# A change to a kernel

A Trainium2 kernel in Tile for eight cores. Each change is traced through the code before it is run; then its result is given, and at the end why.

## The inputs

From the reference program:

~~~python
kernel_name = 'mk_prb_d2_jaxref_r4_bbaa24'
~~~

The reference program's inputs, by name, type and shape, before any split over the cores:

~~~text
L0_attn_hidden_states: bfloat16 [16, 512, 256]
L0_attn_qkv_w: bfloat16 [768, 256]
L0_attn_q_norm_w: bfloat16 [256]
L0_attn_k_norm_w: bfloat16 [256]
L0_attn_lr_proj_w: bfloat16 [12, 256]
L0_attn_lr_proj_b: bfloat16 [12]
L0_attn_w0: bfloat16 [4, 128, 64]
L0_attn_w1: bfloat16 [4, 64, 128]
L0_attn_w2: bfloat16 [4, 128, 64]
L0_ffn_centroids: bfloat16 [16, 256]
L0_ffn_expert_biases: bfloat16 [16]
L0_ffn_Wr: bfloat16 [16, 256, 256]
L0_ffn_br: bfloat16 [16, 256]
L0_ffn_Ws: bfloat16 [2, 256, 256]
L0_ffn_bs: bfloat16 [2, 256]
L1_attn_gamma: bfloat16 [256]
L1_attn_w_qkv: bfloat16 [256, 3072]
L1_attn_w_out: bfloat16 [1024, 256]
L1_ffn_weight: bfloat16 [256, 256]
L1_ffn_alpha: bfloat16 [1]
L1_ffn_bias: bfloat16 [256]
~~~

## The kernel

This version passes the check below. Parts that the changes do not touch are left out, as marked.

~~~python
import concourse.bass as bass
import concourse.tile as tile
from concourse import mybir
from concourse.libnrt import PhysicalAddress, get_dma_mask_from_physical, logical_to_physical_core_id
from concourse.masks import make_identity
FP32 = mybir.dt.float32
F16 = mybir.dt.float16
BF16 = mybir.dt.bfloat16
ACT = mybir.ActivationFunctionType
ALU = mybir.AluOpType
AX = mybir.AxisListType
NB = 2
S = 512
D = 256
NT = S // 128
NE = 16
NH = 16
NP = NH // 2
def input_shard_spec():
    return {"L0_attn_hidden_states": (("core_a", "core_b", "hbm"), None, None)}
def kernel(tc, ins, outs):
    nc = tc.nc
    with nc.allow_low_precision(reason="fp16 activations"), nc.allow_non_contiguous_dma(reason="small weights"):
        _body(tc, nc, ins, outs)
def _body(tc, nc, ins, outs):
    V, G, A, T = nc.vector, nc.gpsimd, nc.scalar, nc.tensor
# ... lines 27 to 29 left out
    with ExitStack() as es:
        wp = es.enter_context(tc.sbuf_pool(name="weights", bufs=1))
        sb = es.enter_context(tc.sbuf_pool(name="work", bufs=1))
        ps = es.enter_context(tc.psum_pool(name="psum", bufs=1))
        dr = es.enter_context(tc.tile_pool(name="dram", bufs=2, space=bass.MemoryType.DRAM))
        def bank(tag, shape=(128, 512), dt=FP32):
            n = {"s": 4, "sm": 2, "acc": 2}[tag]
            return ps.tile(list(shape), dt, name="ps_" + tag, tag=tag, bufs=n)
        def small():
            return bank("sm")
        def small16():
            return bank("sm", (128, 1024), F16)
        xs = []
        for b in range(NB):
            xt = sb.tile([128, NT, D], BF16, name=f"xin{b}")
            nc.scalar.dma_start(out=xt[:], in_=x_in[b].rearrange("(t p) d -> p t d", p=128))
            xs.append(xt)
        def bcast(ap, n):
            return ap[:].rearrange("(o n) -> o n", o=1).to_broadcast([128, n])
        ebias = wp.tile([128, NE], BF16, name="ebias")
        nc.gpsimd.dma_start(out=ebias[:], in_=bcast(ins["L0_ffn_expert_biases"], NE))
        qnw = wp.tile([128, D], BF16, name="qnw")
        nc.gpsimd.dma_start(out=qnw[:], in_=bcast(ins["L0_attn_q_norm_w"], D))
        alpha = wp.tile([128, 1], BF16, name="alpha")
        nc.gpsimd.dma_start(out=alpha[:], in_=bcast(ins["L1_ffn_alpha"], 1))
        gam = wp.tile([128, 2], BF16, name="gam")
        nc.gpsimd.dma_start(out=gam[:], in_=ins["L1_attn_gamma"].rearrange("(k p) -> p k", p=128))
        brp = wp.tile([128, D], BF16, name="brp")
# ... lines 58 to 60 left out
        fbias = wp.tile([1, D], BF16, name="fbias")
        nc.gpsimd.dma_start(out=fbias[:], in_=ins["L1_ffn_bias"][:].rearrange("(o n) -> o n", o=1))
        cT = wp.tile([128, 2, NE], BF16, name="cT")
        nc.sync.dma_start_transpose(out=cT[:], in_=ins["L0_ffn_centroids"][:, :])
        wqT = wp.tile([128, 2, D], BF16, name="wqT")
        nc.sync.dma_start_transpose(out=wqT[:], in_=ins["L0_attn_qkv_w"][0:D, :])
        w02 = wp.tile([128, 2, 4, 64], BF16, name="w02")
        nc.scalar.dma_start(out=w02[:, 0], in_=ins["L0_attn_w0"].rearrange("h c d -> c h d"))
        nc.scalar.dma_start(out=w02[:, 1], in_=ins["L0_attn_w2"].rearrange("h c d -> c h d"))
        w1T = wp.tile([128, 1, 256], BF16, name="w1T")
        nc.sync.dma_start_transpose(out=w1T[:], in_=ins["L0_attn_w1"].rearrange("h o k -> (h o) k"))
        wsT = wp.tile([128, 2, 2 * D], BF16, name="wsT")
# ... lines 73 to 75 left out
        for c in range(2):
            w = sb.tile([128, 2, 8 * D], BF16, name=f"wrT{c}", tag="wrT", bufs=2)
            for j in range(2):
                nc.sync.dma_start_transpose(out=w[:, :, j * 1024:(j + 1) * 1024],
                                            in_=wr_rows[c * 2048 + j * 1024:c * 2048 + (j + 1) * 1024, :])
            wrT.append(w)
        identf = wp.tile([128, 128], F16, name="identf")
        make_identity(nc, identf[:])
        identb = wp.tile([128, 128], BF16, name="identb")
        V.tensor_copy(identb[:], identf[:])
        ones_r = wp.tile([1, 128], BF16, name="ones_r")
        V.memset(ones_r[:], 1.0)
        gz = [wp.tile([128, NT, 128], F16, name=f"gz{b}") for b in range(NB)]
        for b in range(NB):
            G.memset(gz[b][:], 0.0)
            G.memset(gz[b][:, :, 16:18], 0.5)
        epst = wp.tile([128, 2], FP32, name="epst")
        V.memset(epst[:, 0:1], 1e-5)
        V.memset(epst[:, 1:2], 1e-6)
        half = wp.tile([128, 2], FP32, name="half")
        V.memset(half[:], -0.5)
        ws = wp.tile([128, 2, D], F16, name="ws")
        wqs = wp.tile([128, 2, D], F16, name="wqs")
        w02T = wp.tile([128, 2, 2, 128], BF16, name="w02T")
        def setup0():
            V.tensor_tensor(out=wqs[:], in0=wqT[:], in1=qnw[:].unsqueeze(1).to_broadcast([128, 2, D]), op=ALU.mult)
            pst = bank("sm", (128, 2, 2, 128), BF16)
            for w in range(2):
                for p in range(2):
                    T.transpose(pst[:, w, p, :], w02[:, w, 2 * p:2 * p + 2, :].rearrange("p h d -> p (h d)"),
                                identb[:])
            A.activation(w02T[:], pst[:], ACT.Copy)
            wsum = sb.tile([128, 2, D], FP32, name="wsum", tag="sq", bufs=1)
            G.tensor_tensor(out=wsum[:], in0=wsT[:, :, 0:D], in1=wsT[:, :, D:2 * D], op=ALU.add)
            G.tensor_scalar(ws[:], wsum[:], 0.5, 0.0, op0=ALU.mult, op1=ALU.add)
        wqkv = wp.tile([128, 2, 3 * 1024], F16, name="wqkv")
        wo = wp.tile([128, 8, D], BF16, name="wo")
        wff = wp.tile([128, 2, D], BF16, name="wff")
        vaug = [wp.tile([128, NT, NH, 65], F16, name=f"vaug{b}") for b in range(NB)]
        def load1():
            raws = []
            for c in range(3):
                raw = sb.tile([128, 2, 1024], BF16, name="wraw", tag="pt", bufs=4)
                nc.sync.dma_start(out=raw[:], in_=ins["L1_attn_w_qkv"].rearrange("(k p) n -> p k n", p=128)
                                  [:, :, c * 1024:(c + 1) * 1024])
                raws.append(raw)
            return raws
        def load2():
            wfT = sb.tile([128, 2, D], BF16, name="wfT", tag="pt", bufs=4)
            nc.sync.dma_start_transpose(out=wfT[:], in_=ins["L1_ffn_weight"][:, :])
            nc.sync.dma_start(out=wo[:], in_=ins["L1_attn_w_out"].rearrange("(k p) n -> p k n", p=128))
            return wfT
        def setup1(raws, wfT):
            gam1 = wp.tile([128, 2, 2], FP32, name="gam1")
            G.tensor_scalar(gam1[:, 0, :], gam[:], 1.0, 1.0, op0=ALU.add, op1=ALU.mult)
            G.tensor_scalar(gam1[:, 1, :], gam[:], 1.0, 0.125, op0=ALU.add, op1=ALU.mult)
            yield
            for c in range(3):
                for k in range(2):
                    G.tensor_scalar(wqkv[:, k, c * 1024:(c + 1) * 1024], raws[c][:, k, :],
                                    gam1[:, 1 if c == 0 else 0, k:k + 1], 0.0, op0=ALU.mult, op1=ALU.add)
                    yield
            for b in range(NB):
                G.memset(vaug[b][:, :, :, 64:65], 1.0)
            ones_c = wp.tile([128, 128], FP32, name="ones_c")
            G.memset(ones_c[:], 1.0)
            alphaf = wp.tile([128, 1], FP32, name="alphaf")
            G.tensor_copy(alphaf[:], alpha[:])
            yield
            wabs = wp.tile([128, 1], FP32, name="wabs")
            wab = sb.tile([128, 2, D], BF16, name="wab", tag="tpn", bufs=2)
            A.activation(wab[:], wfT[:], ACT.Abs, accum_out=wabs[:])
            pd = small()
            T.matmul(pd[:, 0:1], lhsT=ones_c[:], rhs=wabs[:], start=True, stop=True)
            dl = wp.tile([128, 2], FP32, name="dl")
            V.tensor_scalar(dl[:, 0:1], pd[:, 0:1], 1.0 / (D * D), 0.7, op0=ALU.mult, op1=ALU.mult)
            V.tensor_scalar(dl[:, 1:2], dl[:, 0:1], -1.0, None, op0=ALU.mult)
            yield
            tp = sb.tile([128, 2, D], BF16, name="tp", tag="tpn", bufs=2)
            tn = sb.tile([128, 2, D], BF16, name="tn", tag="tpn", bufs=2)
            V.tensor_scalar(tp[:], wfT[:], dl[:, 0:1], alphaf[:], op0=ALU.is_gt, op1=ALU.mult)
            V.tensor_scalar(tn[:], wfT[:], dl[:, 1:2], alphaf[:], op0=ALU.is_lt, op1=ALU.mult)
            V.tensor_tensor(out=wff[:], in0=tp[:], in1=tn[:], op=ALU.subtract)
        def tr_pe(dst, src, eng):
            ptt = small16()
            v = ptt[:].rearrange("p (k s) -> p k s", k=2)
            for k in range(2):
                for t in range(NT):
                    T.transpose(v[:, k, t * 128:(t + 1) * 128], src[:, t, k * 128:(k + 1) * 128], identf[:])
            if eng is A:
                A.activation(dst[:], v, ACT.Copy)
            else:
                V.tensor_copy(dst[:], v)
        def tr_dma(dst, src):
            nc.sync.dma_start_transpose(out=dst[:], in_=src[:].rearrange("p t s -> p (t s)"))
        class St:
            pass
        sts = [St() for _ in range(NB)]
        junk = wp.tile([128, 8], FP32, name="junk")
        def table(c, func, src):
            A.activation(junk[:, c:c + 1], src, func, scale=0.0)
        table(0, ACT.Sqrt, epst[:, 0:1])
        def stat(name, shape):
            return sb.tile(list(shape), FP32, name=name, tag=name, bufs=2)
        def l0_ln(b):
            z, x = sts[b], xs[b]
            st = stat("st", (128, NT, 6))
            mv = stat("mv", (128, NT, 2))
            rstd = stat("rstd", (128, NT))
            for t in range(NT):
                V.bn_stats(st[:, t, :], x[:, t, :])
                V.bn_aggr(mv[:, t, :], st[:, t, :])
            A.activation(rstd[:], mv[:, :, 1], ACT.Sqrt, bias=epst[:, 0:1])
            if b == 1:
                table(1, ACT.Exp, rstd[:, 0:1])
            V.reciprocal(rstd[:], rstd[:])
            yield
            xn = sb.tile([128, NT, D], F16, name="xn", tag="h2", bufs=4)
            for t in range(NT):
                V.tensor_scalar(xn[:, t, :], x[:, t, :], mv[:, t, 0:1], rstd[:, t:t + 1],
                                op0=ALU.subtract, op1=ALU.mult)
            r1 = stat("r1", (128, NT))
            nmr = stat("nmr", (128, NT))
            V.tensor_scalar(r1[:], rstd[:], 1.0, None, op0=ALU.add)
            V.scalar_tensor_tensor(nmr[:], mv[:, :, 0], -1.0, rstd[:], op0=ALU.mult, op1=ALU.mult)
            z.x1 = sb.tile([128, NT, D], FP32, name="x1", tag="x1", bufs=2)
            for t in range(NT):
                G.tensor_scalar(z.x1[:, t, :], x[:, t, :], r1[:, t:t + 1], nmr[:, t:t + 1],
                                op0=ALU.mult, op1=ALU.add)
            z.xnT = sb.tile([128, 2, S], F16, name="xnT", tag="xnT", bufs=2)
            tr_pe(z.xnT, xn, A if b else V)
            yield
        def l0_router(b):
            z = sts[b]
            xnT = z.xnT
            pr = small()
            prv = pr[:, 0:NT * NE].rearrange("p (t e) -> p t e", t=NT)
            for t in range(NT):
                for k in range(2):
                    T.matmul(prv[:, t, :], lhsT=xnT[:, k, t * 128:(t + 1) * 128], rhs=cT[:, k, :],
                             start=(k == 0), stop=(k == 1))
            def eb(ap):
                return ap[:].unsqueeze(2).to_broadcast([128, NT, NE])
            sh3 = (128, NT, NE)
            sc = stat("sc", sh3)
            V.tensor_tensor(out=sc[:], in0=prv, in1=ebias[:].unsqueeze(1).to_broadcast([128, NT, NE]), op=ALU.add)
            m1 = stat("m1", (128, NT))
            V.tensor_reduce(out=m1[:], in_=sc[:], axis=AX.X, op=ALU.max)
            sd = stat("sd", sh3)
            V.tensor_tensor(out=sd[:], in0=sc[:], in1=eb(m1), op=ALU.subtract)
            ex = stat("ex", sh3)
            A.activation(ex[:], sd[:], ACT.Exp)
            if b == 1:
                table(2, ACT.Sqrt, ex[:, 0, 0:1])
            s2 = stat("s2", sh3)
            V.tensor_scalar(s2[:], sd[:], 0.0, -1e30, op0=ALU.is_ge, op1=ALU.mult)
            V.tensor_tensor(out=s2[:], in0=s2[:], in1=sd[:], op=ALU.add)
            m2 = stat("m2", (128, NT))
            V.tensor_reduce(out=m2[:], in_=s2[:], axis=AX.X, op=ALU.max)
            mask = stat("mask", sh3)
            V.tensor_tensor(out=mask[:], in0=sd[:], in1=eb(m2), op=ALU.is_ge)
            sm = stat("smx", (128, NT))
            V.tensor_reduce(out=sm[:], in_=ex[:], axis=AX.X, op=ALU.add)
            V.reciprocal(sm[:], sm[:])
            V.tensor_tensor(out=ex[:], in0=ex[:], in1=mask[:], op=ALU.mult)
            V.tensor_tensor(out=gz[b][:, :, 0:NE], in0=ex[:], in1=eb(sm), op=ALU.mult)
            yield
            pg = small16()
            for t in range(NT):
                T.transpose(pg[:, t * 128:(t + 1) * 128], gz[b][:, t, :], identf[:])
            z.gT = sb.tile([128, S], F16, name="gT", tag="gT", bufs=2)
            A.activation(z.gT[:], pg[:, 0:S], ACT.Copy)
            gd = dr.tile([NE, S], F16, name="gd", tag="gd")
            nc.sync.dma_start(out=gd[:], in_=z.gT[0:NE, :])
            z.gbs = [None] if b == 0 else []
            for c in range(len(z.gbs), 4):
                gb = sb.tile([128, 4, S], F16, name="gb", tag="gb", bufs=4)
                src = gd[c * 4:(c + 1) * 4, :].rearrange("e s -> (e s)").rearrange("(o n) -> o n", o=1)
                nc.sync.dma_start(out=gb[:].rearrange("p e s -> p (e s)"), in_=src.to_broadcast([128, 4 * S]))
                z.gbs.append(gb)
            yield
        def l0_q(b):
            z = sts[b]
            xnT = z.xnT
            ss = stat("ss", (128, NT))
            sh = stat("sh", (128, NT, 4))
            sqd = sb.tile([128, D], BF16, name="sqd", tag="sqd", bufs=2)
            qh = sb.tile([128, NT, D], F16, name="qh", tag="h2", bufs=4)
            sq = sb.tile([128, NT, D], FP32, name="sq", tag="sq", bufs=1)
            pws = []
            for a in range(2):
                t2 = slice(2 * a, 2 * a + 2)
                pq = bank("acc" if b == 0 else "s")
                pw_ = bank("s")
                for dst, w in ((pq, wqT), (pw_, wqs)):
                    for c in range(2):
                        t = 2 * a + c
                        for k in range(2):
                            T.matmul(dst[:, c * D:(c + 1) * D], lhsT=xnT[:, k, t * 128:(t + 1) * 128],
                                     rhs=w[:, k, :], start=(k == 0), stop=(k == 1))
                for c in range(2):
# ... lines 277 to 281 left out
            for a in range(2):
                t2 = slice(2 * a, 2 * a + 2)
                V.tensor_reduce(out=sh[:, t2, :], in_=sq[:, t2].rearrange("p t (h d) -> p t h d", h=4),
                                axis=AX.X, op=ALU.add)
            rms = stat("rms", (128, NT))
            A.activation(rms[:], ss[:], ACT.Sqrt, scale=1.0 / D, bias=epst[:, 1:2])
            shf = sh[:].rearrange("p t h -> p (t h)")
            A.activation(shf, shf, ACT.Sqrt)
            if b == 1:
                table(3, ACT.Silu, shf[:, 0:1])
            V.scalar_tensor_tensor(sh[:], rms[:].unsqueeze(2).to_broadcast([128, NT, 4]), 1e-5, sh[:],
                                   op0=ALU.mult, op1=ALU.add)
            V.reciprocal(sh[:], sh[:])
            for a in range(2):
                V.tensor_tensor(out=qh[:, 2 * a:2 * a + 2].rearrange("p t (h d) -> p (t h) d", h=4),
                                in0=pws[a][:].rearrange("p (g d) -> p g d", d=64),
                                in1=sh[:, 2 * a:2 * a + 2].rearrange("p t h -> p (t h)").unsqueeze(2)
                                .to_broadcast([128, 8, 64]), op=ALU.mult)
            yield
            qhT = sb.tile([128, 2, S], F16, name="qhT", tag="qhT", bufs=1)
            tr_pe(qhT, qh, A)
            yield
            z.hT = sb.tile([128, 4, S], F16, name="hT", tag="hT", bufs=2)
            for h in range(4):
                r = slice((h % 2) * 64, (h % 2) * 64 + 64)
                pab = []
                for w in range(2):
                    pw2 = bank("s")
                    T.matmul(pw2[:], lhsT=w02T[r, w, h // 2, :], rhs=qhT[r, h // 2, :], start=True, stop=True)
                    pab.append(pw2)
                sa = sb.tile([128, S], F16, name="sa", tag="sa", bufs=2)
                A.activation(sa[:], pab[0][:], ACT.Silu)
                if b == 1 and h == 3:
                    table(4, ACT.Sqrt, sa[:, 0:1])
                V.tensor_tensor(out=z.hT[:, h, :], in0=sa[:], in1=pab[1][:], op=ALU.mult)
                yield
        def l0_moe(b):
            z = sts[b]
            accb = [bank("acc") for _ in range(2)]
            z.acc = [accb[t // 2][:, (t % 2) * D:(t % 2 + 1) * D] for t in range(NT)]
            acc = z.acc
            gus = {}
            def mkgu(c):
                gu = sb.tile([128, 4, 2, S], F16, name="gu", tag="gu", bufs=2)
                if z.gbs[c] is None:
                    pbs = []
                    for e in range(4):
                        pb = bank("s")
                        T.matmul(pb[:], lhsT=identf[:, c * 4 + e:c * 4 + e + 1].to_broadcast([128, 128]), rhs=z.gT[:],
                                 start=True, stop=True)
                        pbs.append(pb)
                    for e in range(4):
                        V.tensor_tensor(out=gu[:, e], in0=z.xnT[:],
                                        in1=pbs[e][:].unsqueeze(1).to_broadcast([128, 2, S]), op=ALU.mult)
                else:
                    for e in range(4):
                        eng = G if ((b == 1 or c == 3) and e % 2 == 1) else V
                        eng.tensor_tensor(out=gu[:, e], in0=z.xnT[:],
                                          in1=z.gbs[c][:, e, :].unsqueeze(1).to_broadcast([128, 2, S]), op=ALU.mult)
                gus[c] = gu
            mkgu(0)
            yield
            if b == 0:
                for i in range(6):
                    T.matmul(acc[i % NT], lhsT=z.gT[:, 0:128], rhs=ws[:, i % 2, :], start=True, stop=True,
                             skip_group_check=True)
            for t in range(NT):
                ts = slice(t * 128, (t + 1) * 128)
                for k in range(2):
                    T.matmul(acc[t], lhsT=z.xnT[:, k, ts], rhs=ws[:, k, :], start=(k == 0 and t % 2 == 0), stop=False,
                             skip_group_check=True)
                T.matmul(acc[t], lhsT=z.gT[:, ts], rhs=brp[:], start=False, stop=False, skip_group_check=True)
            yield
            for c in range(4):
                if c + 1 < 4:
                    mkgu(c + 1)
                for t in range(NT):
                    ts = slice(t * 128, (t + 1) * 128)
                    for e in range(4):
                        for k in range(2):
                            ee = c * 4 + e
                            T.matmul(acc[t], lhsT=gus[c][:, e, k, ts],
                                     rhs=wrT[ee // 8][:, k, (ee % 8) * D:(ee % 8 + 1) * D],
                                     start=False, stop=False, skip_group_check=True)
                        if e % 2 == 1 and (c < 3 or e < 3):
                            yield
                    if c == 3:
                        for h in range(4):
                            T.matmul(acc[t][:, h * 64:(h + 1) * 64], lhsT=z.hT[:, h, ts],
                                     rhs=w1T[:, 0, h * 64:(h + 1) * 64], start=False, stop=(h == 3),
                                     skip_group_check=True)
                        yield
        def l0_post(b):
            z = sts[b]
            x1 = z.x1
            st2 = stat("st", (128, NT, 6))
            mv2 = stat("mv", (128, NT, 2))
            xh = sb.tile([128, NT, D], F16, name="xh", tag="h2", bufs=4)
            zr = sb.tile([128, NT, D], F16, name="zr", tag="h2", bufs=4)
            z.zT = sb.tile([128, 2, S], F16, name="zT", tag="zT", bufs=2)
            z.xhT = sb.tile([128, NT * 2, 128], F16, name="xhT", tag="xhT", bufs=2)
            inv_c = 16.0 / 1e-12
            tiny = 1e-36
            def transposes(hf):
                ptt = small16()
                v = ptt[:, 0:512].rearrange("p (k s) -> p k s", k=2)
                for k in range(2):
                    for j in range(2):
                        T.transpose(v[:, k, j * 128:(j + 1) * 128], zr[:, 2 * hf + j, k * 128:(k + 1) * 128], identf[:])
                V.tensor_copy(z.zT[:, :, hf * 256:(hf + 1) * 256], v)
            for hf in range(2):
                t2 = slice(2 * hf, 2 * hf + 2)
                pv = stat("pv%d" % hf, (128, 2, 2))
                nm2 = stat("nm2%d" % hf, (128, 2, 2))
                for t in (2 * hf, 2 * hf + 1):
                    V.tensor_tensor(out=x1[:, t, :], in0=z.acc[t], in1=x1[:, t, :], op=ALU.add)
                    V.bn_stats(st2[:, t, :], x1[:, t, :])
                    V.bn_aggr(mv2[:, t, :], st2[:, t, :])
                    if b == 1 and t % 2 == 0:
                        yield
                E = V if b == 0 else G
                if b == 0:
                    V.tensor_scalar(pv[:, 0, :], mv2[:, t2, 1], tiny, None, op0=ALU.max)
                E.tensor_scalar(pv[:, 1, :], mv2[:, t2, 1], 1e-5, None, op0=ALU.add)
                if b == 0:
                    A.activation(pv[:], pv[:], ACT.Sqrt)
                    if hf == 1:
                        table(5, ACT.Exp, pv[:, 0, 0:1])
                    V.reciprocal(pv[:], pv[:])
                    V.scalar_tensor_tensor(pv[:, 0, :], pv[:, 1, :], inv_c, pv[:, 0, :], op0=ALU.mult, op1=ALU.min)
                    V.scalar_tensor_tensor(nm2[:], mv2[:, t2, 0].unsqueeze(1).to_broadcast([128, 2, 2]), -1.0, pv[:],
                                           op0=ALU.mult, op1=ALU.mult)
                else:
                    G.tensor_tensor(out=pv[:, 1, :], in0=pv[:, 1, :], in1=half[:], op=ALU.pow)
                    G.tensor_tensor(out=pv[:, 0, :], in0=mv2[:, t2, 1], in1=pv[:, 1, :], op=ALU.mult)
                    G.tensor_tensor(out=pv[:, 0, :], in0=pv[:, 0, :], in1=pv[:, 1, :], op=ALU.mult)
                    G.tensor_scalar(pv[:, 0, :], pv[:, 0, :], inv_c ** -2, None, op0=ALU.max)
                    G.tensor_tensor(out=pv[:, 0, :], in0=pv[:, 0, :], in1=half[:], op=ALU.pow)
                    G.tensor_tensor(out=pv[:, 0, :], in0=pv[:, 0, :], in1=pv[:, 1, :], op=ALU.mult)
                    G.tensor_tensor(out=nm2[:], in0=pv[:], in1=mv2[:, t2, 0].unsqueeze(1).to_broadcast([128, 2, 2]),
                                    op=ALU.mult)
                    G.tensor_scalar(nm2[:], nm2[:], -1.0, None, op0=ALU.mult)
                for j in range(2):
                    t = 2 * hf + j
                    E.tensor_scalar(zr[:, t, :], x1[:, t, :], pv[:, 0, j:j + 1], nm2[:, 0, j:j + 1],
                                    op0=ALU.mult, op1=ALU.add)
                for j in range(2):
                    t = 2 * hf + j
                    G.tensor_scalar(xh[:, t, :], x1[:, t, :], pv[:, 1, j:j + 1], nm2[:, 1, j:j + 1],
                                    op0=ALU.mult, op1=ALU.add)
                yield
                if b == 0:
                    transposes(hf)
            if b == 1:
                yield
                transposes(0)
                yield
                transposes(1)
            tr_dma(z.xhT, xh)
            yield
        def v_proj(b, t, c, tag, eng):
            zT = sts[b].zT
            pv = bank(tag)
            for k in range(2):
# ... lines 446 to 449 left out
            def fin():
                if eng is A:
                    A.activation(dst, src, ACT.Copy)
                else:
                    V.tensor_copy(dst, src)
# ... lines 455 to 458 left out
        def qk_half(g, w, tag="sm"):
            b, p = divmod(g, NP)
            zT = sts[b].zT
            if w == 0:
                qks[g] = sb.tile([128, 2, S], F16, name="qk", tag="qk", bufs=3)
            qk = qks[g]
            pk = bank(tag)
            for k in range(2):
                T.matmul(pk[:], lhsT=wqkv[:, k, w * 1024 + p * 128:w * 1024 + (p + 1) * 128],
                         rhs=zT[:, k, :], start=(k == 0), stop=(k == 1))
            def fin():
                A.activation(qk[:, w, :], pk[:], ACT.Copy)
            return A, fin
        def pv_mm(g, hh, po, its):
            b, p = divmod(g, NP)
            pov = po[:, 0:NT * 65].rearrange("p (t d) -> p t d", t=NT)
            for it in its:
                for jt in range(NT):
                    T.matmul(pov[:, it, :], lhsT=pts[g, hh][:, it * NT + jt, :],
                             rhs=vaug[b][:, jt, 2 * p + hh, :], start=(jt == 0), stop=(jt == NT - 1))
        def pv_fin(g, hh, po):
            b, p = divmod(g, NP)
            h = 2 * p + hh
            pov = po[:, 0:NT * 65].rearrange("p (t d) -> p t d", t=NT)
            ao = sts[b].ao
            def fin():
                rc = sb.tile([128, NT], FP32, name="rc", tag="rc", bufs=4)
                V.reciprocal(rc[:], pov[:, :, 64])
                V.tensor_tensor(out=ao[:, :, h * 64:(h + 1) * 64], in0=pov[:, :, 0:64],
                                in1=rc[:].unsqueeze(2).to_broadcast([128, NT, 64]), op=ALU.mult)
            return V, fin
        def attend(g, hh):
            po = small()
            for _ in range(2 if g >= NP - LAG else 0):
                T.matmul(po[:, 260:512], lhsT=identf[:], rhs=wqkv[:, 0, 0:252], start=True, stop=True)
            pv_mm(g, hh, po, range(NT))
            del pts[g, hh]
            return pv_fin(g, hh, po)
        def ptr_pe(g, it, pe):
            pa = small16()
            for hh in range(2):
                for jt in range(NT):
                    T.transpose(pa[:, (hh * NT + jt) * 128:(hh * NT + jt + 1) * 128],
                                pe[hh][:, it, jt * 128:(jt + 1) * 128], identf[:])
            def fin():
                for hh in range(2):
                    src = pa[:, hh * 512:(hh + 1) * 512].rearrange("p (t s) -> p t s", t=NT)
                    V.tensor_copy(pts[g, hh][:, it * NT:(it + 1) * NT, :], src)
            return V, fin
        LAG = 2
        last_pe = []
        def layer1(g0, g1, side, side2):
            for g in range(g0, g1):
                if g < g1:
                    b, p = divmod(g, NP)
                    if p == 0:
                        sts[b].ao = sb.tile([128, NT, NH * 64], F16, name="ao", tag=("ao" if b == 0 else "gu"),
                                            bufs=(1 if b == 0 else 2))
                    qk = qks[g]
                    pe = [sb.tile([128, NT, S], F16, name="pe", tag="pe", bufs=4) for _ in range(2)]
                    nm = sb.tile([128, NT, 2], FP32, name="nm", tag="nm", bufs=4)
                for it in range(NT):
# ... lines 521 to 530 left out
                    if g == g1 - 1:
                        if it == 0:
                            last_pe.extend(pe)
                            for hh in range(2):
                                pts[g, hh] = sb.tile([128, NT * NT, 128], F16, name="pt", tag="pt", bufs=4)
# ... lines 536 to 558 left out
                if g < g1 - 1:
                    for hh in range(2):
                        pt = sb.tile([128, NT * NT, 128], F16, name="pt", tag="pt", bufs=4)
                        nc.sync.dma_start_transpose(out=pt[:], in_=pe[hh][:].rearrange("p t s -> p (t s)"))
                        pts[g, hh] = pt
        def project_out(b):
            z = sts[b]
            z.y = sb.tile([128, NT, D], BF16, name="y", tag="y", bufs=2)
# ... lines 567 to 575 left out
            for p in range(NP + 1):
                if p < NP:
# ... lines 578 to 580 left out
                    aoT = sb.tile([128, NT, 128], F16, name="aoT", tag="h2", bufs=4)
# ... lines 582 to 593 left out
        def landing(n, tag):
            every = [sb.tile([128, 8, NT // n * D], BF16, name="every", tag=tag, bufs={"wrT": 2, "gb": 4}[tag])
                     for _ in range(n)]
            for e in every:
                G.memset(e[:, 1:8, :], 0.0)
            return every
        def gather(b, every):
# ... lines 601 to 621 left out
            def store(c, own, eng):
                ts = slice(c * tn, (c + 1) * tn)
                if own:
                    eng.dma_start(out=ov[b][:, 0, ts], in_=y[:, ts])
                else:
                    for t in range(tn):
                        eng.dma_start(out=ov[b][:, 1:8, c * tn + t], in_=every[c][:, 1:8, t * D:(t + 1) * D])
            return store
        from itertools import chain, islice
        def run(gen):
            for _ in gen:
                pass
        def weave2(ga, gb):
            live = [ga, gb]
            while live:
                for q in list(live):
                    try:
                        next(q)
                    except StopIteration:
                        live.remove(q)
                yield
        def weave(ga, gb):
            live = [ga, gb]
            while live:
                for q in list(live):
                    try:
                        next(q)
                    except StopIteration:
                        live.remove(q)
        EN = mybir.EngineType
        with tc.manual_schedule(engines={EN.Pool, EN.SP}):
            run(l0_ln(0))
            n1 = l0_ln(1)
            next(n1)
            r0, r1 = l0_router(0), l0_router(1)
            next(r0)
            setup0()
            run(n1)
            run(r0)
            q0, q1 = l0_q(0), l0_q(1)
            next(q0)
            next(q0)
            m0 = l0_moe(0)
            next(m0)
            next(r1)
            raws = load1()
            su = setup1(raws, load2())
            for _ in range(8):
                next(su)
            run(r1)
            next(m0)
            next(q0)
            for _ in range(3):
                next(q1)
            weave(m0, chain(q0, q1, su))
            moe1 = l0_moe(1)
            next(moe1)
            run(l0_post(0))
            for e, f in [qk_half(0, 0, "s"), qk_half(0, 1, "s")]:
                f()
            for _ in range(8):
                next(moe1)
        post1 = l0_post(1)
        sidedone = []
        def step(gen):
            try:
                next(gen)
                return True
            except StopIteration:
                return False
        proj = {}
        stores = []
        every = {}
        def side(g, it):
            if g < 2:
                u = g * 4 + it
                return [v_proj(0, u // 2, u % 2, "sm", A if u % 2 else V)]
            if NP <= g < NP + 2:
                u = (g - NP) * 4 + it
                return [v_proj(1, u // 2, u % 2, "acc", A if u % 2 else V)]
            return []
        def side2(g, it):
            if g < NP:
                if g < 6 and not sidedone:
                    if g == 0 and it < 2:
                        return
                    for _ in range(1 if g < 2 or it % 2 else 2):
                        if not step(moe1):
                            sidedone.append(1)
                            break
                else:
                    step(post1)
                if g == NP - 1 and it == 1:
                    run(post1)
            elif g < NP + 2:
                return
            elif g < NP + 5:
                if g == NP + 2 and it == 0:
# ... lines 720 to 739 left out
        with tc.manual_schedule(engines={EN.PE, EN.DVE, EN.Activation, EN.SP, EN.Pool}):
            layer1(0, 2 * NP, side, side2)
            g = 2 * NP - 1
            def now(e_f):
                e_f[1]()
# ... lines 745 to 765 left out
~~~

## The check

Each version is built for the chip and then run in the instruction-level simulator with its race detector on. The run must end, and the outputs must be finite and agree with the reference within bounds. A version can fail by a data race, a semaphore race, a deadlock, NaN or inf, wrong values, a read of memory that it has not written, or a refusal by the build. The simulator fills memory that was never written with NaN and refuses most reads of bytes that still belong to an earlier tile. Tile gives a tile its slot at its first write; tiles of one tag take their slots in the order in which the code first writes them, while other ready work may be reordered; a deadlock over slots is found when the kernel is built. The race detector takes semaphore waits and drains, with what follows from them, as order. Queue order serves between TensorE's matmuls and transposes, except in the row-tile case below; on another engine it does not order a compute instruction's write after an earlier compute instruction's read, whatever the distance. It also counts as data races, when nothing orders them, two engines on one PSUM bank and 32-partition quadrant, reads included; two matmuls from different row tiles of one tiling mode into one bank and quadrant; and two Pool instructions in which different Q7 cores both read or both write the same 16 partitions, the cores being counted from each operand's start partition. A wait on an engine's compute instruction covers its earlier compute instructions. Most reads of SBUF or PSUM bytes last written under another tensor's name are refused, padding included.

## Change 1, to the kernel above

~~~diff
--- before.py
+++ after.py
@@ -82,7 +82,6 @@
         identf = wp.tile([128, 128], F16, name="identf")
         make_identity(nc, identf[:])
         identb = wp.tile([128, 128], BF16, name="identb")
-        V.tensor_copy(identb[:], identf[:])
         ones_r = wp.tile([1, 128], BF16, name="ones_r")
         V.memset(ones_r[:], 1.0)
         gz = [wp.tile([128, NT, 128], F16, name=f"gz{b}") for b in range(NB)]
@@ -98,7 +97,7 @@
         wqs = wp.tile([128, 2, D], F16, name="wqs")
         w02T = wp.tile([128, 2, 2, 128], BF16, name="w02T")
         def setup0():
-            V.tensor_tensor(out=wqs[:], in0=wqT[:], in1=qnw[:].unsqueeze(1).to_broadcast([128, 2, D]), op=ALU.mult)
+            G.tensor_tensor(out=wqs[:], in0=wqT[:], in1=qnw[:].unsqueeze(1).to_broadcast([128, 2, D]), op=ALU.mult)
             pst = bank("sm", (128, 2, 2, 128), BF16)
             for w in range(2):
                 for p in range(2):
@@ -174,38 +173,54 @@
         junk = wp.tile([128, 8], FP32, name="junk")
         def table(c, func, src):
             A.activation(junk[:, c:c + 1], src, func, scale=0.0)
-        table(0, ACT.Sqrt, epst[:, 0:1])
         def stat(name, shape):
             return sb.tile(list(shape), FP32, name=name, tag=name, bufs=2)
-        def l0_ln(b):
-            z, x = sts[b], xs[b]
-            st = stat("st", (128, NT, 6))
-            mv = stat("mv", (128, NT, 2))
-            rstd = stat("rstd", (128, NT))
-            for t in range(NT):
-                V.bn_stats(st[:, t, :], x[:, t, :])
-                V.bn_aggr(mv[:, t, :], st[:, t, :])
-            A.activation(rstd[:], mv[:, :, 1], ACT.Sqrt, bias=epst[:, 0:1])
-            if b == 1:
-                table(1, ACT.Exp, rstd[:, 0:1])
-            V.reciprocal(rstd[:], rstd[:])
-            yield
-            xn = sb.tile([128, NT, D], F16, name="xn", tag="h2", bufs=4)
-            for t in range(NT):
-                V.tensor_scalar(xn[:, t, :], x[:, t, :], mv[:, t, 0:1], rstd[:, t:t + 1],
-                                op0=ALU.subtract, op1=ALU.mult)
-            r1 = stat("r1", (128, NT))
-            nmr = stat("nmr", (128, NT))
-            V.tensor_scalar(r1[:], rstd[:], 1.0, None, op0=ALU.add)
-            V.scalar_tensor_tensor(nmr[:], mv[:, :, 0], -1.0, rstd[:], op0=ALU.mult, op1=ALU.mult)
-            z.x1 = sb.tile([128, NT, D], FP32, name="x1", tag="x1", bufs=2)
-            for t in range(NT):
-                G.tensor_scalar(z.x1[:, t, :], x[:, t, :], r1[:, t:t + 1], nmr[:, t:t + 1],
-                                op0=ALU.mult, op1=ALU.add)
-            z.xnT = sb.tile([128, 2, S], F16, name="xnT", tag="xnT", bufs=2)
-            tr_pe(z.xnT, xn, A if b else V)
-            yield
-        def l0_router(b):
+        class Ln:
+            def __init__(self, b):
+                self.b, self.x, self.z = b, xs[b], sts[b]
+                self.st = stat("st", (128, NT, 6))
+                self.mv = stat("mv", (128, NT, 2))
+                self.rstd = stat("rstd", (128, NT))
+                self.r1 = stat("r1", (128, NT))
+                self.nmr = stat("nmr", (128, NT))
+                self.xn = sb.tile([128, NT, D], F16, name="xn", tag="h2", bufs=4)
+                self.z.x1 = sb.tile([128, NT, D], FP32, name="x1", tag="x1", bufs=2)
+                self.z.xnT = sb.tile([128, 2, S], F16, name="xnT", tag="xnT", bufs=2)
+            def stats(self, t):
+                V.bn_stats(self.st[:, t, :], self.x[:, t, :])
+            def aggr(self, t):
+                V.bn_aggr(self.mv[:, t, :], self.st[:, t, :])
+            def sqrt(self):
+                A.activation(self.rstd[:], self.mv[:, :, 1], ACT.Sqrt, bias=epst[:, 0:1])
+            def recip(self):
+                V.reciprocal(self.rstd[:], self.rstd[:])
+            def coef(self):
+                V.scalar_tensor_tensor(self.nmr[:], self.mv[:, :, 0], -1.0, self.rstd[:], op0=ALU.mult, op1=ALU.mult)
+                V.tensor_scalar(self.r1[:], self.rstd[:], 1.0, None, op0=ALU.add)
+            def norm(self, t):
+                if self.b == 0:
+                    V.tensor_scalar(self.xn[:, t, :], self.x[:, t, :], self.mv[:, t, 0:1], self.rstd[:, t:t + 1],
+                                    op0=ALU.subtract, op1=ALU.mult)
+                else:
+                    A.activation(self.xn[:, t, :], self.x[:, t, :], ACT.Identity, scale=self.rstd[:, t:t + 1],
+                                 bias=self.nmr[:, t:t + 1])
+            def resid(self):
+                for t in range(NT):
+                    G.tensor_scalar(self.z.x1[:, t, :], self.x[:, t, :], self.r1[:, t:t + 1], self.nmr[:, t:t + 1],
+                                    op0=ALU.mult, op1=ALU.add)
+            def turn(self):
+                self.ptt = small16()
+                v = self.ptt[:].rearrange("p (k s) -> p k s", k=2)
+                for t in range(NT):
+                    for k in range(2):
+                        T.transpose(v[:, k, t * 128:(t + 1) * 128], self.xn[:, t, k * 128:(k + 1) * 128], identf[:])
+            def turned(self):
+                V.tensor_copy(self.z.xnT[:], self.ptt[:].rearrange("p (k s) -> p k s", k=2))
+        def l0_router(b, fills=()):
+            fills = list(fills)
+            def fill():
+                if fills:
+                    fills.pop(0)()
             z = sts[b]
             xnT = z.xnT
             pr = small()
@@ -219,26 +234,39 @@
             sh3 = (128, NT, NE)
             sc = stat("sc", sh3)
             V.tensor_tensor(out=sc[:], in0=prv, in1=ebias[:].unsqueeze(1).to_broadcast([128, NT, NE]), op=ALU.add)
+            fill()
             m1 = stat("m1", (128, NT))
             V.tensor_reduce(out=m1[:], in_=sc[:], axis=AX.X, op=ALU.max)
+            fill()
             sd = stat("sd", sh3)
             V.tensor_tensor(out=sd[:], in0=sc[:], in1=eb(m1), op=ALU.subtract)
+            fill()
             ex = stat("ex", sh3)
             A.activation(ex[:], sd[:], ACT.Exp)
             if b == 1:
                 table(2, ACT.Sqrt, ex[:, 0, 0:1])
             s2 = stat("s2", sh3)
             V.tensor_scalar(s2[:], sd[:], 0.0, -1e30, op0=ALU.is_ge, op1=ALU.mult)
+            fill()
             V.tensor_tensor(out=s2[:], in0=s2[:], in1=sd[:], op=ALU.add)
+            fill()
             m2 = stat("m2", (128, NT))
             V.tensor_reduce(out=m2[:], in_=s2[:], axis=AX.X, op=ALU.max)
+            fill()
             mask = stat("mask", sh3)
             V.tensor_tensor(out=mask[:], in0=sd[:], in1=eb(m2), op=ALU.is_ge)
+            fill()
             sm = stat("smx", (128, NT))
             V.tensor_reduce(out=sm[:], in_=ex[:], axis=AX.X, op=ALU.add)
+            fill()
             V.reciprocal(sm[:], sm[:])
+            fill()
             V.tensor_tensor(out=ex[:], in0=ex[:], in1=mask[:], op=ALU.mult)
+            fill()
             V.tensor_tensor(out=gz[b][:, :, 0:NE], in0=ex[:], in1=eb(sm), op=ALU.mult)
+            fill()
+            while fills:
+                fill()
             yield
             pg = small16()
             for t in range(NT):
@@ -324,15 +352,14 @@
             def mkgu(c):
                 gu = sb.tile([128, 4, 2, S], F16, name="gu", tag="gu", bufs=2)
                 if z.gbs[c] is None:
-                    pbs = []
+                    gb = sb.tile([128, 4, S], F16, name="gb", tag="gb", bufs=4)
                     for e in range(4):
                         pb = bank("s")
                         T.matmul(pb[:], lhsT=identf[:, c * 4 + e:c * 4 + e + 1].to_broadcast([128, 128]), rhs=z.gT[:],
                                  start=True, stop=True)
-                        pbs.append(pb)
-                    for e in range(4):
+                        A.activation(gb[:, e, :], pb[:], ACT.Copy)
                         V.tensor_tensor(out=gu[:, e], in0=z.xnT[:],
-                                        in1=pbs[e][:].unsqueeze(1).to_broadcast([128, 2, S]), op=ALU.mult)
+                                        in1=gb[:, e, :].unsqueeze(1).to_broadcast([128, 2, S]), op=ALU.mult)
                 else:
                     for e in range(4):
                         eng = G if ((b == 1 or c == 3) and e % 2 == 1) else V
@@ -353,10 +380,12 @@
                 T.matmul(acc[t], lhsT=z.gT[:, ts], rhs=brp[:], start=False, stop=False, skip_group_check=True)
             yield
             for c in range(4):
-                if c + 1 < 4:
+                if c + 1 < 4 and b == 0:
                     mkgu(c + 1)
                 for t in range(NT):
                     ts = slice(t * 128, (t + 1) * 128)
+                    if c + 1 < 4 and b == 1 and t == 1:
+                        mkgu(c + 1)
                     for e in range(4):
                         for k in range(2):
                             ee = c * 4 + e
@@ -389,6 +418,49 @@
                     for j in range(2):
                         T.transpose(v[:, k, j * 128:(j + 1) * 128], zr[:, 2 * hf + j, k * 128:(k + 1) * 128], identf[:])
                 V.tensor_copy(z.zT[:, :, hf * 256:(hf + 1) * 256], v)
+            if b == 0:
+                pvs = [stat("pv%d" % h, (128, 2, 2)) for h in range(2)]
+                nms = [stat("nm2%d" % h, (128, 2, 2)) for h in range(2)]
+                for hf in range(2):
+                    t2 = slice(2 * hf, 2 * hf + 2)
+                    pv = pvs[hf]
+                    for t in (2 * hf, 2 * hf + 1):
+                        V.tensor_tensor(out=x1[:, t, :], in0=z.acc[t], in1=x1[:, t, :], op=ALU.add)
+                    for t in (2 * hf, 2 * hf + 1):
+                        V.bn_stats(st2[:, t, :], x1[:, t, :])
+                    for t in (2 * hf, 2 * hf + 1):
+                        V.bn_aggr(mv2[:, t, :], st2[:, t, :])
+                    V.tensor_scalar(pv[:, 0, :], mv2[:, t2, 1], tiny, None, op0=ALU.max)
+                    V.tensor_scalar(pv[:, 1, :], mv2[:, t2, 1], 1e-5, None, op0=ALU.add)
+                    A.activation(pv[:], pv[:], ACT.Sqrt)
+                table(5, ACT.Exp, pvs[1][:, 0, 0:1])
+                yield
+                def stage(fn):
+                    for hf in range(2):
+                        fn(hf, pvs[hf], nms[hf], slice(2 * hf, 2 * hf + 2))
+                def scale(hf):
+                    for j in range(2):
+                        t = 2 * hf + j
+                        V.tensor_scalar(zr[:, t, :], x1[:, t, :], pvs[hf][:, 0, j:j + 1], nms[hf][:, 0, j:j + 1],
+                                        op0=ALU.mult, op1=ALU.add)
+                    for j in range(2):
+                        t = 2 * hf + j
+                        G.tensor_scalar(xh[:, t, :], x1[:, t, :], pvs[hf][:, 1, j:j + 1], nms[hf][:, 1, j:j + 1],
+                                        op0=ALU.mult, op1=ALU.add)
+                stage(lambda hf, pv, nm2, t2: V.reciprocal(pv[:], pv[:]))
+                stage(lambda hf, pv, nm2, t2: V.scalar_tensor_tensor(
+                    pv[:, 0, :], pv[:, 1, :], inv_c, pv[:, 0, :], op0=ALU.mult, op1=ALU.min))
+                stage(lambda hf, pv, nm2, t2: V.scalar_tensor_tensor(
+                    nm2[:], mv2[:, t2, 0].unsqueeze(1).to_broadcast([128, 2, 2]), -1.0, pv[:],
+                    op0=ALU.mult, op1=ALU.mult))
+                scale(0)
+                scale(1)
+                yield
+                transposes(0)
+                yield
+                transposes(1)
+                tr_dma(z.xhT, xh)
+                return
             for hf in range(2):
                 t2 = slice(2 * hf, 2 * hf + 2)
                 pv = stat("pv%d" % hf, (128, 2, 2))
@@ -405,8 +477,6 @@
                 E.tensor_scalar(pv[:, 1, :], mv2[:, t2, 1], 1e-5, None, op0=ALU.add)
                 if b == 0:
                     A.activation(pv[:], pv[:], ACT.Sqrt)
-                    if hf == 1:
-                        table(5, ACT.Exp, pv[:, 0, 0:1])
                     V.reciprocal(pv[:], pv[:])
                     V.scalar_tensor_tensor(pv[:, 0, :], pv[:, 1, :], inv_c, pv[:, 0, :], op0=ALU.mult, op1=ALU.min)
                     V.scalar_tensor_tensor(nm2[:], mv2[:, t2, 0].unsqueeze(1).to_broadcast([128, 2, 2]), -1.0, pv[:],
@@ -649,38 +719,76 @@
                     except StopIteration:
                         live.remove(q)
         EN = mybir.EngineType
-        with tc.manual_schedule(engines={EN.Pool, EN.SP}):
-            run(l0_ln(0))
-            n1 = l0_ln(1)
-            next(n1)
-            r0, r1 = l0_router(0), l0_router(1)
-            next(r0)
-            setup0()
-            run(n1)
-            run(r0)
-            q0, q1 = l0_q(0), l0_q(1)
-            next(q0)
-            next(q0)
-            m0 = l0_moe(0)
-            next(m0)
-            next(r1)
+        with tc.manual_schedule(engines={EN.Pool, EN.SP, EN.Activation}):
+            n0, n1 = Ln(0), Ln(1)
+            with tc.manual_schedule(engines={EN.PE, EN.DVE}):
+                table(0, ACT.Sqrt, epst[:, 0:1])
+                for t in range(NT):
+                    n0.stats(t)
+                    if t > 0:
+                        n0.aggr(t - 1)
+                n0.aggr(NT - 1)
+                n0.sqrt()
+                n1.stats(0)
+                n0.recip()
+                n1.aggr(0)
+                for t in range(NT):
+                    n0.norm(t)
+                n0.turn()
+                n0.coef()
+                n0.resid()
+                n1.stats(1)
+                n1.stats(2)
+                n1.aggr(1)
+                n0.turned()
+                n1.stats(3)
+                n1.aggr(2)
+                n1.aggr(3)
+                n1.sqrt()
+                table(1, ACT.Exp, n1.rstd[:, 0:1])
+                def norm1():
+                    n1.coef()
+                    for t in range(NT):
+                        n1.norm(t)
+                r0 = l0_router(0, [n1.recip, norm1, lambda: V.tensor_copy(identb[:], identf[:])])
+                next(r0)
+                setup0()
+                q0, q1 = l0_q(0), l0_q(1)
+                next(q0)
+                run(r0)
+                m0 = l0_moe(0)
+                next(m0)
+                n1.turn()
+                n1.turned()
+                n1.resid()
+                next(m0)
+                next(q0)
+                r1 = l0_router(1)
+                next(r1)
             raws = load1()
             su = setup1(raws, load2())
             for _ in range(8):
                 next(su)
             run(r1)
-            next(m0)
             next(q0)
             for _ in range(3):
                 next(q1)
             weave(m0, chain(q0, q1, su))
             moe1 = l0_moe(1)
             next(moe1)
-            run(l0_post(0))
-            for e, f in [qk_half(0, 0, "s"), qk_half(0, 1, "s")]:
-                f()
-            for _ in range(8):
+            with tc.manual_schedule(engines={EN.PE, EN.DVE}):
+                p0 = l0_post(0)
+                next(p0)
                 next(moe1)
+                next(moe1)
+                next(moe1)
+                next(p0)
+                next(p0)
+                next(moe1)
+                run(p0)
+                qs = [qk_half(0, 0, "s"), qk_half(0, 1, "s")]
+                for e, f in qs:
+                    f()
         post1 = l0_post(1)
         sidedone = []
         def step(gen):
~~~

### Trace

1. The hunks in the diff's order.
   - The `identb` copy leaves its place and becomes a router fill on DVE.
   - `wqs` moves from DVE to Pool (SBUF operands).
   - `l0_ln` becomes class `Ln`, with the same tags (`st`, `mv`, `rstd`, `r1`, `nmr`, `h2`, `x1`, `xnT`). For b=1, `norm` runs on ScalarE as Identity.
   - `l0_router` receives `fills`.
   - `mkgu` stages a PSUM broadcast in a new `gb` tile, written by ScalarE.
   - `l0_moe` delays `mkgu(c+1)` for b=1.
   - `l0_post` gets a separate path for b=0, split at yields.
   - The prologue is reordered: Activation joins the manually ordered engines, and an inner block orders PE and DVE. The generator steps of `q0` and `m0` change places.

2. Is `identb` written before it is read? The third fill runs inside `next(r0)`, after `sd`. `setup0()`, whose transposes read it, comes after. The tile is the same and the name is the same, so it closes.

3. Is `wqs` legal on Pool? `wqT`, `qnw` and `wqs` are all in SBUF; the Trainium skill's PSUM page bars GpSimd from PSUM only. `q0` reads `wqs` after `setup0()`. `wsum`, in tag `sq` with one buffer, is read by Pool's `ws` before `sq` needs the slot. Nothing there forms a cycle.

4. Do `Ln` and the fills read unwritten bytes? `n0.stats(0)` to `(3)` and `n0.aggr(0)` to `(3)` come before `n0.sqrt`. For n1, `stats(0..3)` and `aggr(0..3)` precede `n1.sqrt`. Fill 1 is `n1.recip`. Fill 2 first writes `nmr` and `r1`, then calls `norm(0..3)`. `n1.turn` reads `xn` afterwards, and `n1.resid` follows `coef`. An ACTIVATE takes per-partition scale and bias, so the operands are legal. These reads are covered.

5. Tag `sm` has two slots. The order is `n0.ptt`, `pr` of r0, `pst`, `pg` of r0, `n1.ptt`, `pr` of r1. `n0.turned` frees slot one before `pst`, `sc` frees `pr` before `pg`, and the w02T activation frees `pst` before `n1.ptt`. Each release stands earlier in the code than the write that needs it.

6. Tag `gb` has four slots. r0's DMAs write three tiles, and the ScalarE tile in `mkgu(0)` is the fourth. r1's four DMAs then need releases from m0's `mkgu(1..3)`, which come later in the code. DVE is not manually ordered at that point, and `mkgu(1)` needs only an earlier DMA and a free `gu` slot. This is a delay on SP and not, by itself, a cycle.

7. The step counts of `l0_q` come next. Lines 277 to 281 are left out, and they sit between the matmuls of the `a` loop and the reductions. Whether they yield must follow from the version that passes. Its prologue takes `next(q0)` three times, then `next(q1)` three times, then `chain(q0, q1, su)`.
   Suppose there is no yield. Then q0 has done its first part, `tr_pe` and h=0, and q1 likewise, before q0 does h=1. `qhT` has `bufs=1`, so q1's `qhT` waits for q0's matmuls h=1 to 3. Their `pw2` tiles in tag `s` come after those of q1's h=0, which need q1's `qhT`. That is a cycle in a version that passes. So at least one yield lies in those lines.

8. The first possible place is inside the `a` loop, between a=0 and a=1. Tag `acc` has two slots, and q0 takes one per trip: `pq = bank("acc" if b == 0 else "s")`. Before the change, `next(q0)` twice wrote both `pq` tiles, with `m0`'s accumulators behind them. After the change the order is `next(q0)`, `run(r0)`, `next(m0)`, `next(m0)`, `next(q0)`.
   - `next(q0)` writes `pq` of a=0: acc tile 1.
   - The first `next(m0)` runs `mkgu(0)` and writes no acc tile.
   - The second runs the warm-up and the opening matmuls: `accb[0]` and `accb[1]`, acc tiles 2 and 3. Tile 3 takes the slot that the squares of a=0 release.
   - The second `next(q0)` writes `pq` of a=1, acc tile 4.

   Tile 4 needs `accb[0]` or `accb[1]` released. Both are read last in `l0_post(0)`, at `in0=z.acc[t]`, after the c=3 matmuls with `lhsT=z.hT[:, h, ts]`. `hT` comes from q0, which needs a=1 finished. That is a cycle of slot waits, in the code order of one tag and with PE manually ordered as well.

9. The other possible place is after the whole `a` loop, as a single yield. Then acc tiles 1 and 2 are both `pq` and step 8 vanishes. In the new order q0 has done its first part, its statistics and `tr_pe`, and q1's three steps end with `tr_pe(qhT, qh, A)`. That ScalarE copy is the first write of q1's `qhT` and needs q0's `qhT` released, that is, q0's matmuls for h=0 to 3.
   Those write eight `s` tiles into four slots. h=0 and h=1 fill them, and h=2 needs the release by `A.activation(sa[:], pab[0][:], ACT.Silu)` for h=0. That Silu is later in the code than q1's copy, and Activation is now manually ordered: `engines={EN.Pool, EN.SP, EN.Activation}`. So the copy waits for h=2 and 3, h=2 waits for the Silu, and the Silu waits behind the copy. Before the change Activation was free and the Silu could go first. This too is a cycle.

10. Could a yield in the inner `c` loop avoid both? The first `next(q0)` would then stop after a=0, c=0, and the later a=1 would still ask for an acc tile behind `accb`. Step 8 holds again.

11. The remaining places. In `l0_post(0)`, `st2`, `mv2`, `pvs` and `nms` are written before `stage` and `scale` read them, and `transposes` follows both `scale` calls. `mkgu(c+1)` for b=1 at t=1 comes before trip c+1 reads `gus[c+1]`. These close without a wrong value.

12. Weighing: the printed lines, with the passing version as a constraint, leave a circular slot wait at each natural place for the hidden yield. Either `acc` tile 4 stands behind m0's accumulators, or q1's `qhT` copy stands ahead of q0's Silus on an ordered ScalarE queue. Neither depends on timing, and slot cycles are found when the kernel is built, ahead of any race or value. The remaining doubt is the unseen lines of `l0_q`. The forecast is a deadlock, with the `acc` tag as the likelier cycle.

Verdict before the run: it deadlocks (chance of passing: 12 in 100).

### Result

The version deadlocked.

~~~text
concourse.bass_interp.DeadlockException: Deadlock detected!
Tile ps_acc_361 (needed by I-363, InstMatmult from kernel.py::302) is waiting for a slot of tag 'acc' of pool 'psum' (bufs=2); all of that tag's slots are held by ps_acc_309, ps_acc_310.
If the tiles on a line above must be live at the same time, raise bufs= for their tag or give some of them another tag.
Core 0, ins I-364, InstMatmult from kernel.py::302 deadlocked waiting for instruction I-363, InstMatmult from kernel.py::302 to start in instruction I-364
Core 0, ins I-365, InstMatmult from kernel.py::302 deadlocked waiting for instruction I-364, InstMatmult from kernel.py::302 to start in instruction I-365
Core 0, ins I-371, InstActivation from kernel.py::305 deadlocked waiting for instruction I-366, InstMatmult from kernels/tile_ow
~~~

## Trying a fix

Step 8 holds: `ps_acc_309` and `ps_acc_310` are `accb[0]` and `accb[1]`. Line 302 is the `T.matmul(dst` line in `l0_q`, so `ps_acc_361` is `pq` of a=1. The second `next(q0)` must precede the second `next(m0)`. The message is cut.

~~~diff
--- before.py
+++ after.py
@@ -762,6 +762,6 @@
                 n1.turned()
                 n1.resid()
+                next(q0)
                 next(m0)
-                next(q0)
                 r1 = l0_router(1)
                 next(r1)
~~~

Both `pq` tiles now come before `accb`, and their ScalarE reads, likely all in the left-out lines, free both `acc` slots. In tag `s`, `pw_` of a=0 stays held, but the four `pb` tiles are freed by copies that come first in order. The later `next(q0)` reaches the statistics, so q1's `qhT` waits only for earlier work. The remaining risk is a second fault in the reordered prologue or in the left-out lines. Chance of passing: 85 in 100.

The patched version passed the check.

The pass confirms that the second `next(q0)` writes a=1's `pq`; the patched version was not run on a chip. The patch cures the fault by swapping two generator steps, and the rest of the change stays. It gives up placing the opening `acc` matmuls of m0 ahead of a=1's. That the squares free `pq`, and that the third step reaches the statistics, remain readings of left-out lines.

## Why change 1 failed

The fault is a slot cycle in tag `acc`. The deciding rule is stated with the check: a slot goes to a tile at its first write, and within a tag the first writes keep code order, so the early `bank("acc")` calls in `l0_moe` reserve nothing. Before the change, the first two of the three `next(q0)` calls preceded even the first `next(m0)`, so both `pq` tiles had their turn ahead of `accb`.

On a chip. The build stops while the instructions are being ordered, so no program exists and nothing reaches a chip.

The trace in hindsight. The forecast was right, and step 8, named there as the likelier cycle, decided it. Steps 7 to 10 rested on the unprinted yield of `l0_q`. The message puts a=1's `pq` after both `accb` tiles, so q0 stops between the two trips and step 9's premise of one yield after the whole `a` loop does not hold. The patched version keeps Activation ordered and runs the same three steps of q0 and q1 before the weave, and it passes, so it has no such cycle. Step 10's inner yield is excluded too: with it, the patched version would still ask for a=1's tile behind `accb`. Step 8's "squares of a=0" as the release was a guess: the message shows that a=0's `pq` had given up its slot, since both slots are held by `accb`, but not which instruction read it last. Step 6's reading that tag `gb` makes no cycle stands.

To carry over. When generator steps are reordered, list the first writes to each shared pool tag in the new order, and check that no tile waits behind holders whose release depends on that same tile's results.
